# A change to a kernel

A Trainium2 kernel in raw Bass. Each change is traced through the code before it is run; then its result is given, and at the end why.

## The inputs

From the reference program:

~~~python
kernel_name = 'mk_vit_tower_d1_tok_img256_r4_2e78d6'
~~~

The reference program's inputs, by name, type and shape:

~~~text
x: float32 [4, 64, 64, 64]
L0_tok_qkv_w: float32 [192, 64]
L0_tok_qkv_b: float32 [192]
L0_tok_proj_w: float32 [64, 64]
L0_tok_proj_b: float32 [64]
L0_attn_norm_w: float32 [64]
L0_attn_in_proj_w: float32 [256, 64]
L0_attn_conv_w: float32 [128, 1, 4]
L0_attn_conv_b: float32 [128]
L0_attn_A_log: float32 [128, 16]
L0_attn_projB_w: float32 [16, 128]
L0_attn_projC_w: float32 [16, 128]
L0_attn_projDelta_w: float32 [128, 128]
L0_attn_projDelta_b: float32 [128]
L0_attn_D: float32 [128]
L0_attn_out_proj_w: float32 [64, 128]
L0_ffn_router_w1: float32 [64, 32]
L0_ffn_router_b1: float32 [32]
L0_ffn_router_w2: float32 [32, 6]
L0_ffn_router_b2: float32 [6]
L0_ffn_expert_w1: float32 [6, 64, 64]
L0_ffn_expert_b1: float32 [6, 64]
L0_ffn_expert_w2: float32 [6, 64, 64]
L0_ffn_expert_b2: float32 [6, 64]
L0_ffn_expert_w3: float32 [6, 64, 64]
L0_ffn_expert_b3: float32 [6, 64]
~~~

## The kernel

This version passes the check below. Parts that the changes do not touch are left out, as marked.

~~~python
from contextlib import ExitStack
import numpy as np
import concourse.bass as bass
from concourse import mybir
F32 = mybir.dt.float32
F32R = mybir.dt.float32r
ALU = mybir.AluOpType
ACT = mybir.ActivationFunctionType
X_AXIS = mybir.AxisListType.X
B, IMG, C = 4, 64, 64
HEADS, HD, WIN = 8, 8, 8
L = IMG * IMG
CH = 1024
NCH = B * L // CH
PER_IMAGE = L // CH
BAND = 512
NW = IMG // WIN
# ... lines 18 to 20 left out
E, EP, RH = 6, 3, 32
LN_EPS = 1e-5
RMS_EPS = 1.1920929e-07
SCALE = HD ** -0.5
KEPT = [("ident", 128), ("wq", 128), ("wq2", 128), ("wk", 128), ("wk2", 128), ("wv", 128), ("bias_qk", 4),
        ("cos", 64), ("sin", 64), ("wp", 128), ("conv_b", 1), ("delta_b", 1),
# ... lines 27 to 36 stand in the diff
    for name, n in plan:
        out[name] = (at, at + n)
        at += n
    return out, at
# ... lines 41 to 46 stand in the diff
A_USES += [(f"T{_w}", 1) for _w in range(NW)] + [("oT", 0), ("proj", 1)]
# ... lines 48 to 57 stand in the diff
class Signal:
    def __init__(self, sem, per):
        self.sem, self.per = sem, per
    def at(self, chunk, k):
        value = chunk * self.per + k
        return max(value, 0) if isinstance(value, int) else value
class Use:
    def __init__(self, bank, filled, drained, index):
        self.bank, self.index = bank, index
        self.fills, self.drains = filled, drained
        self.filled, self.drained = filled.sem, drained.sem
    def opens(self, chunk):
        return self.drains.at(chunk, self.index)
    def full(self, chunk):
        return self.fills.at(chunk, self.index + 1)
    def empty(self, chunk):
        return self.drains.at(chunk, self.index + 1)
def tower(nc, x, packed, select, out):
    with ExitStack() as ctx:
        def sb(name, shape, dt=F32):
            return ctx.enter_context(nc.sbuf_tensor(name, shape, dt))
        def sem(name):
            return ctx.enter_context(nc.semaphore(name))
        def sig(name, per):
            return Signal(sem(name), per)
        psum = [ctx.enter_context(nc.psum_tensor(f"bank{i}", [128, 512], F32)) for i in range(8)]
        decay_ps, b_ps, y_ps = psum[0:2], psum[2], psum[3]
        def bank_uses(stage, uses, first):
            count = [sum(b == bank for _, b in uses) for bank in range(max(b for _, b in uses) + 1)]
            signals = [(Signal(sem(f"{stage}_filled{b}"), n), Signal(sem(f"{stage}_drained{b}"), n))
                       for b, n in enumerate(count)]
            return {name: Use(psum[first + b], *signals[b], [n for n, x in uses if x == b].index(name))
                    for name, b in uses}
# ... lines 91 to 101 stand in the diff
        a_neg = sb("a_neg", [128, NU])
        h_bias = sb("h_bias", [128, C])
        rw2_2 = sb("rw2_2", [2 * RH, 2 * E])
        rb1_2 = sb("rb1_2", [2 * RH, 1])
        xin = sb("xin", [128, 8, C])
        xT = sb("xT", [128, NW * 64])
        rot = sb("rot", [128, 4, 512])
        q_diag = sb("q_diag", [128, NW, 128])
# ... lines 110 to 115 stand in the diff
        att = sb("att", [128, NW, C])
        attT = xT
        hid = sb("hid", [128, NW, C])
        cen = sb("cen", [128, NW, C])
        sq = sb("sq", [128, NW, C])
# ... lines 121 to 131 left out
        hc = sb("hc", [128, 8, BAND])
        state = sb("state", [128, NU])
        y_gated = sb("y_gated", [128, NW, 2, 64])
        h1 = sb("h1", [128, NW, C])
        fcen = sb("fcen", [128, NW, C])
        fsq = sb("fsq", [128, NW, C])
        fn = fsq
        st_f = sb("st_f", [128, 20, NW])
        rt = sb("rt", [128, 14, NW, E])
# ... lines 141 to 154 stand in the diff
            lo2, hi2 = lo + a, hi if b is None else lo + b
            if lo >= N_KEPT:
                return once[:, lo2 - N_KEPT:hi2 - N_KEPT]
            return wts[:, lo2:hi2]
        def rows(name, n, a=0, b=None):
            return col(name, a, b)[0:n]
        loaded, staged, placed = sem("loaded"), sem("staged"), sem("placed")
# ... lines 162 to 167 stand in the diff
        ln1_dve = sig("ln1_dve", 16)
        ln1_act = sig("ln1_act", 5)
        ln1_pool = sig("ln1_pool", 4)
        tail_kept = sig("tail_kept", 1)
# ... lines 172 to 189 left out
        route_dve = sig("route_dve", 25)
# ... lines 191 to 193 left out
        def past(k):
            return not isinstance(k, int) or k >= 0
# ... lines 196 to 198 left out
        def has(k):
            return not isinstance(k, int) or 0 <= k < NCH
# ... lines 201 to 215 left out
        def _(sp):
# ... lines 217 to 234 left out
            def heads(k, first, last):
                if first == 0:
                    sp.wait_ge(roped.sem, roped.at(k, 1))
                for i in range(first, last):
                    half, h = i // HEADS, i % HEADS
# ... lines 240 to 242 left out
            def queries(k):
                sp.wait_ge(roped.sem, roped.at(k, 2))
# ... lines 245 to 248 left out
            def keep(k, which):
                dram, src, done = ((delta_dram, delta, 3), (xdel_dram, xdel, 4))[which]
                sp.wait_ge(soft_pool.sem, soft_pool.at(k, done))
                sp.dma_start(dram[bass.ts(k, DI), :], src[:, :]).then_inc(kept.sem, 16)
            def store(k, first, last):
                if first == 0:
                    sp.wait_ge(F["out"].drained, F["out"].empty(k))
                for i in range(first, last):
                    par, r = i // WIN, i % WIN
                    dst = out[bass.ts(k * 2 + par, WIN), :, :].rearrange("i (w j) h -> i j w h", w=NW)
                    sp.dma_start(dst[r], res[8 * i:8 * i + 8, :, :]).then_inc(stored.sem, 16)
            def body(c, odd):
                for n in range(SLOTS):
                    far = ahead(c, n, 5)
                    if far:
                        spread_delta(*far)
# ... lines 265 to 272 stand in the diff
                        if 16 <= n < 21:
                            heads(c + 3, 3 * (n - 16), 16 if n == 20 else 3 * (n - 15))
                        if n == 21:
                            queries(c + 3)
                    if has(c + 1):
                        if n == 20:
                            keep(c + 1, 0)
                        if n == 22:
                            keep(c + 1, 1)
# ... lines 282 to 299 stand in the diff
        def _(pe):
            ident = col("ident")
            def turn(to, src, unit, waits):
# ... lines 303 to 305 left out
            def spread_b(k, q, h):
# ... lines 307 to 310 left out
                pe.matmul(b_ps[:, :], col("wb"), xz[:, q, h, :], start=True, stop=True).then_inc(b_full.sem, 1)
            def collect(k, q, quad):
# ... lines 313 to 317 left out
                for g in range(4):
                    n = 4 * quad + g
                    pe.wait_ge(weighted.sem, weighted.at(k, n + 1))
                    last = pe.matmul(y_ps[32 * g:32 * g + 32, :], col("y_sel", 32 * i, 32 * i + 32), hc[:, n % 8, :],
                                     start=False, stop=True, skip_group_check=True)
                last.then_inc(y_quads.sem, 1)
            def fill(use, k):
                if use.index or past(k - 1):
                    pe.wait_ge(use.drained, use.opens(k))
            def attend(k, s):
                if s == 0:
# ... lines 329 to 331 left out
                    for i in range(8):
                        half, at = i // 4, 128 * (i % 4)
# ... lines 334 to 342 left out
                for v in range(2):
                    if s == 5 + v:
                        use = A[f"v{v}"]
                        fill(use, k)
                        for i in range(4):
                            w = 4 * v + i
                            for half in range(2):
                                last = pe.matmul(use.bank[64 * half:64 * half + 64, 128 * i:128 * i + 128],
# ... lines 351 to 358 left out
                if s == 30:
# ... lines 360 to 362 left out
                    for i in range(4):
                        last = pe.transpose(use.bank[:, 128 * i:128 * i + 128], att[:, 2 * i:2 * i + 2, :], ident)
                    last.then_inc(use.filled, 1)
                if s == 31:
                    use = A["proj"]
                    fill(use, k)
                    pe.wait_ge(A["oT"].drained, A["oT"].empty(k))
                    for i in range(4):
                        last = pe.matmul(use.bank[:, 128 * i:128 * i + 128], attT[:, 128 * i:128 * i + 128], col("wp"),
                                         start=True, stop=True)
                    last.then_inc(use.filled, 1)
# ... lines 374 to 378 left out
                pe.matmul(use.bank[:, :], q_diag[:, w, :], k_heads[:, w, :, :], start=True, stop=True)\
                  .then_inc(use.filled, 1)
# ... lines 381 to 395 stand in the diff
                    pe.wait_ge(A["v1"].drained, A["v1"].empty(k))
                    pe.wait_ge(A["v0"].drained, A["v0"].empty(k))
                pe.wait_ge(A[f"T{w}"].drained, A[f"T{w}"].empty(k))
                use = A[f"P{w}"]
                fill(use, k)
                for hp in range(4):
                    for par in range(2):
                        last = pe.matmul(use.bank[64 * par:64 * par + 64, 18 * hp:18 * hp + 18],
                                         probsT[:, w % 2, 128 * hp + 64 * par:128 * hp + 64 * par + 64],
                                         v_diag[:, w, 4 * par + hp, :], start=True, stop=True)
                last.then_inc(use.filled, 1)
            def prepare(k, q, n):
                for s, i2 in ((4, 0), (5, 1)):
                    if n == s:
# ... lines 410 to 412 left out
                        for i in range(4):
                            last = turn(use.bank[0:64, 128 * i:128 * i + 128], xn[:, 4 * i2 + i, :], ident, i == 0)
                        last.then_inc(use.filled, 1)
                for h in range(2):
# ... lines 417 to 424 left out
                    if n == 8 + h:
                        use = Bk[f"z{h}"]
                        fill(use, k)
                        pe.matmul(use.bank[:, :], z_w[:, :], xnT[:, 2 + at:2 + at + BAND], start=True, stop=True)\
                          .then_inc(use.filled, 1)
# ... lines 430 to 436 stand in the diff
                fill(use, k)
                pe.matmul(use.bank[:, :], col(wt), xz[:, q, h, :], start=True, stop=True).then_inc(use.filled, 1)
            def second(k, q, n):
                if n == 2:
                    if past(k - 2):
# ... lines 442 to 448 stand in the diff
                    for w in range(NW):
                        last = pe.matmul(use.bank[:, C * w:C * w + C], y_gated[:, w, :, :], col("w_out"),
                                         start=True, stop=True)
                    last.then_inc(use.filled, 1)
                if n == 12:
                    use = F["fT"]
                    fill(use, k)
                    pe.wait_ge(ln2_pool.sem, ln2_pool.at(k, 2))
                    for i in range(4):
                        last = pe.transpose(use.bank[:, 128 * i:128 * i + 128], fn[:, 2 * i:2 * i + 2, :], ident)
                    last.then_inc(use.filled, 1)
                if n == 13:
# ... lines 461 to 467 stand in the diff
                    for i in range(4):
# ... lines 469 to 571 stand in the diff
        def _(act):
            def tables(name):
                act.preload_act_table_set(name)
            def copy(out_, in_):
                return act.activation(out_, in_, ACT.Copy)
# ... lines 577 to 583 left out
            def values_out(k, s):
                if s in AT["P"]:
                    w = AT["P"].index(s)
                    use = A[f"P{w}"]
                    act.wait_ge(use.filled, use.full(k))
                    if w == 0 and past(k - 1):
                        act.wait_ge(att_ready.sem, att_ready.at(k - 1, 1))
                    copy(pv[:, w, :, :], use.bank[:, 0:72].rearrange("p (h c) -> p h c", h=HEADS)).then_inc(use.drained, 1)
            def attend(k, s):
                if s == 0:
                    use = A["xT"]
                    act.wait_ge(use.filled, use.full(k))
                    copy(xT[:, :].rearrange("p (w i j) -> p w i j", w=NW, i=WIN),
                         use.bank[:, :].rearrange("p (i w j) -> p w i j", w=NW, i=WIN)).then_inc(use.drained, 1)
                for v in range(2):
                    if s == 5 + v:
                        use = A[f"v{v}"]
                        act.wait_ge(use.filled, use.full(k))
                        for half in range(2):
                            p = slice(64 * half, 64 * half + 64)
                            last = copy(v_diag[p, 4 * v:4 * v + 4, :, 9 * half:9 * half + 8],
# ... lines 605 to 628 left out
            def prepare(k, q, n):
                for s, i2 in ((4, 0), (5, 1)):
                    if n == s:
# ... lines 632 to 635 left out
                        for par in range(2):
                            for half in range(2):
                                at = 2 + half + BAND * par
                                dst = xnT[64 * half:64 * half + 64, at:at + BAND].rearrange(
                                    "p (i w j) -> p w i j", i=8, w=8)[:, 4 * i2:4 * i2 + 4, :, :]
                                src = use.bank[0:64, :].rearrange("p (w a i j) -> p w a i j", w=4, a=2, i=8)[:, :, par, :, :]
                                last = copy(dst, src)
                        last.then_inc(use.drained, 1)
                for h in range(2):
# ... lines 645 to 651 left out
                    if n == 8 + h:
                        use = Bk[f"z{h}"]
                        act.wait_ge(use.filled, use.full(k))
                        copy(xz[:, q, 2 + h, :], use.bank[:, :]).then_inc(use.drained, 1)
                if n == 10:
                    tables("silu_and_others")
                    act.wait_ge(Bk["z1"].drained, Bk["z1"].empty(k))
                    act.activation(xz[:, q, :, :], xz[:, q, :, :], ACT.Silu).then_inc(silu_ready.sem, 1)
                    tables("natural_log_exp_and_others")
                for h in range(2):
                    if n == 11 + h:
                        use = Bk[f"d{h}"]
                        at = slice(BAND * h, BAND * h + BAND)
                        act.wait_ge(use.filled, use.full(k))
# ... lines 666 to 668 left out
                        act.activation(delta[:, at], use.bank[:, :], ACT.Relu, bias=col("delta_b"))
                        act.activation(ex_d[:, at], use.bank[:, :], ACT.Abs, bias=col("delta_b")).then_inc(use.drained, 1)
                if n == 13:
                    act.wait_ge(Bk["d1"].drained, Bk["d1"].empty(k))
# ... lines 673 to 679 stand in the diff
                    rep(k, "c1", 1)
            def rep(k, name, h):
                use = Bk[name]
                act.wait_ge(use.filled, use.full(k))
                if past(k - 1):
                    act.wait_ge(weighted.sem, weighted.at(k - 1, NU * h + NU))
                copy(c_rep[:, BAND * h:BAND * h + BAND], use.bank[:, :]).then_inc(use.drained, 1)
            def experts(k, n):
                if n == 6:
                    act.wait_ge(ln2_pool.sem, ln2_pool.at(k, 1))
                    act.activation(fsq[:, :, :], fcen[:, :, :], ACT.Square).then_inc(ln2_act.sem, 1)
                if n == 9:
                    inv_root(k, st_f, ln2_dve, (4, 3), ln2_act, (2, 4))
                if n == 12:
                    use = F["fT"]
                    act.wait_ge(use.filled, use.full(k))
                    copy(fT[:, :], use.bank[:, :]).then_inc(use.drained, 1)
                if n == 13:
# ... lines 698 to 704 stand in the diff
                if n == 18:
                    act.wait_ge(route_dve.sem, route_dve.at(k, 14))
                    act.activation(st_f[:, 14, :], st_f[:, 13, :], ACT.Exp).then_inc(route_act.sem, 1)
                if 24 <= n < 24 + 2 * EP:
                    i = n - 24
                    use = W[f"wb_{PAIRED[i]}"]
                    act.wait_ge(use.filled, use.full(k))
# ... lines 712 to 734 stand in the diff
                    if has(k):
                        values_out(k, s)
                    far = ahead(c, n, 2)
                    if far:
# ... lines 739 to 765 stand in the diff
            def refine(k, st, done, at, v, r0, dst, tmp):
                dve.tensor_tensor(st[:, tmp, :], st[:, r0, :], st[:, r0, :], ALU.mult).then_inc(done.sem, 1)
# ... lines 768 to 773 left out
                dve.tensor_tensor(st[:, dst, :], st[:, tmp, :], st[:, r0, :], ALU.mult).then_inc(done.sem, 1)
# ... lines 775 to 860 left out
                    dve.tensor_scalar(xnT[:, 0:3], xnT[:, CH:CH + 3], col("keep")[:, bass.ds(k, 1)], None, ALU.mult)\
# ... lines 862 to 867 left out
            def experts(k, q, n):
                st, done = st_f, ln2_dve
                if n == 5:
                    use = F["mo"]
                    dve.wait_ge(use.filled, use.full(k))
                    dve.wait_ge(ln1_pool.sem, ln1_pool.at(k, 4))
                    dve.tensor_tensor(h1[:, :, :], use.bank[:, :].rearrange("p (w h) -> p w h", w=NW), h_ln[:, q, :, :], ALU.add)\
                       .then_inc(use.drained, 1)
                    dve.wait_ge(F["mo"].drained, F["mo"].empty(k))
                    dve.tensor_reduce(st[:, 0, :], h1[:, :, :], X_AXIS, ALU.add).then_inc(done.sem, 1)
                    dve.wait_ge(done.sem, done.at(k, 1))
                    dve.tensor_scalar(st[:, 1, :], st[:, 0, :], 1.0 / C, None, ALU.mult).then_inc(done.sem, 1)
                if n == 8:
                    dve.wait_ge(ln2_act.sem, ln2_act.at(k, 1))
                    dve.tensor_reduce(st[:, 2, :], fsq[:, :, :], X_AXIS, ALU.add).then_inc(done.sem, 1)
                    dve.wait_ge(done.sem, done.at(k, 3))
                    dve.tensor_scalar(st[:, 3, :], st[:, 2, :], 1.0 / C, LN_EPS, ALU.mult, ALU.add).then_inc(done.sem, 1)
                if n == 10:
                    dve.wait_ge(ln2_act.sem, ln2_act.at(k, 3))
# ... lines 887 to 893 stand in the diff
                        dve.wait_ge(stored.sem, stored.at(k - 1, 256))
                    dve.tensor_tensor(res[:, :, :], use.bank[:, :].rearrange("p (w h) -> p w h", w=NW), h1[:, :, :],
                                      ALU.add).then_inc(use.drained, 1)
            def route(k, n):
# ... lines 898 to 903 left out
                if n == 15:
                    use = F["lg"]
                    dve.wait_ge(use.filled, use.full(k))
                    dve.tensor_tensor(rt[:, 0, :, :], use.bank[:, 0:NW * E].rearrange("p (w e) -> p w e", w=NW), rb2, ALU.add)\
                       .then_inc(use.drained, 1)
                    dve.wait_ge(F["lg"].drained, F["lg"].empty(k))
# ... lines 910 to 949 left out
                if n == 19:
# ... lines 951 to 960 left out
                    dve.tensor_copy(w_parts[:, :, 0, :], rt[:, 13, :, :]).then_inc(done.sem, 1)
# ... lines 962 to 964 left out
            def body(c, odd):
                for n in range(SLOTS):
# ... lines 967 to 974 left out
                            feed(*near)
                    if has(c - 1) and n == 2:
# ... lines 977 to 984 stand in the diff
                        attend(k, s)
                    if has(c + 2):
                        normalize(c + 2, n)
# ... lines 988 to 1011 stand in the diff
            def center(k, src, mean, dst, done):
                pool.tensor_tensor(dst[:, :, :], src[:, :, :], mean.unsqueeze(2).to_broadcast([128, NW, C]),
                                   ALU.subtract).then_inc(done.sem, 1)
            def scale(k, src, r, dst, done):
                pool.tensor_tensor(dst[:, :, :], src[:, :, :], r.unsqueeze(2).to_broadcast([128, NW, C]),
                                   ALU.mult).then_inc(done.sem, 1)
            def weigh(k, n):
                h, g = n // NU, group(n)
                pool.wait_ge(scanned.sem, scanned.at(k, n + 1))
                if n % NU == 0:
                    pool.wait_ge(Bk[f"c{h}"].drained, Bk[f"c{h}"].empty(k))
# ... lines 1023 to 1028 left out
                else:
                    pool.tensor_tensor(state[:, g:g + 1], hs[:, n % 4, BAND - 1:BAND],
                                       col("keep")[:, bass.ds(k + 1, 1)], ALU.mult).then_inc(stated.sem, 1)
# ... lines 1032 to 1073 left out
            def experts(k, n):
                if n == 5:
                    pool.wait_ge(ln2_dve.sem, ln2_dve.at(k, 2))
                    center(k, h1, st_f[:, 1, :], fcen, ln2_pool)
                if n == 11:
                    pool.wait_ge(ln2_dve.sem, ln2_dve.at(k, 8))
                    pool.wait_ge(ln2_pool.sem, ln2_pool.at(k, 1))
                    scale(k, fcen, st_f[:, 6, :], fn, ln2_pool)
                if 25 <= n < 25 + 2 * EP:
                    i = n - 25
                    j = PAIRED[i]
                    pool.wait_ge(W[f"wb_{j}"].drained, W[f"wb_{j}"].empty(k))
                    pool.tensor_tensor(ew[:, j, :], ew[:, j, :], wb[:, i % 2, :], ALU.mult).then_inc(weighed.sem, 1)
            def body(c, odd):
                for n in range(SLOTS):
# ... lines 1089 to 1091 left out
                    if has(c - 1):
                        experts(c - 1, n)
                    if has(k):
                        attend(k, s)
                    if has(c + 2):
# ... lines 1097 to 1113 stand in the diff
    s = np.zeros((128, N_SELECT), np.float32)
    def put(name, a, row=0, at=0):
        lo = COL[name][0] + at
        w[row:row + a.shape[0], lo:lo + a.shape[1]] = a
# ... lines 1118 to 1121 left out
    parts = [qkv[0:C], qkv[0:C][swap], qkv[C:2 * C], qkv[C:2 * C][swap]]
    biases = [qb[0:C], qb[0:C][swap], qb[C:2 * C], qb[C:2 * C][swap]]
    for half in range(2):
        at = 64 * half
# ... lines 1126 to 1146 left out
    for half in range(2):
# ... lines 1148 to 1184 left out
        for part in range(2):
# ... lines 1186 to 1195 left out
    packed, select = pack(v)
# ... lines 1197 to 1203 left out
~~~

## The check

Each version is built for the chip and then run in the instruction-level simulator with its race detector on. The run must end, and the outputs must be finite and agree with the reference within bounds. A version can fail by a data race, a semaphore race, a deadlock, NaN or inf, wrong values, a read of memory that it has not written, or a refusal by the build. The simulator fills memory that was never written with NaN and refuses most reads of bytes that still belong to an earlier tile.

## Change 1, to the kernel above

~~~diff
--- before.py
+++ after.py
@@ -27,10 +27,11 @@
         ("wdelta", 128), ("wb", 128), ("wc", 128), ("y_sel", 128),
         ("w_out", 64), ("rw1", 2 * RH), ("rb2", E), ("rev", E),
         ("ew1", 2 * EP * 128), ("eb1", EP), ("ew2", EP * 128), ("eb2", EP), ("ew3", EP * C),
-        ("eb3", NW * C), ("keep", NCH + 1)]
+        ("keep", NCH + 1)]
 ONCE = [("bv_rep", 128), ("wp_row", 64), ("normw", 1), ("conv_in", 128), ("conv_tap", 256), ("z_in", 128),
         ("d_skip", 1), ("a_log", NU), ("rb1", 1), ("rw2", E), ("headmask", 8)]
-PACKED = KEPT + ONCE
+APART = [("eb3", NW * C)]
+PACKED = KEPT + ONCE + APART
 SELECT = [("unit_sel", 8 * 128), ("w_sel", EP * 128)]
 def columns(plan):
     at, out = 0, {}
@@ -41,6 +42,7 @@
 COL, N_PACKED = columns(PACKED)
 SEL, N_SELECT = columns(SELECT)
 N_KEPT = sum(n for _, n in KEPT)
+N_ONCE = sum(n for _, n in ONCE)
 A_USES = [("xT", 0), ("k", 1), ("k2", 0), ("q", 1), ("q2", 0), ("v0", 0), ("v1", 1), ("S0", 0), ("S1", 0)]
 for _w in range(NW):
     A_USES += [(f"P{_w}", 0)] + ([(f"S{_w + 2}", 0)] if _w + 2 < NW else [])
@@ -48,10 +50,13 @@
 B_USES = [(n, 0) for n in ("n0", "n1", "conv0", "conv1", "z0", "z1", "d0", "d1", "c0", "c1")]
 PAIRED = (0, 3, 1, 4, 2, 5)
 W_USES = [(f"wb_{_j}", 0) for _j in PAIRED]
-EXPERTS_AT = {(16, False): "h2_0", (16, True): "h1_3", (17, False): "h2_3", (18, False): "h1_1", (19, False): "h2_1",
-              (20, False): "h1_4", (21, False): "h2_4", (21, True): "wT_0", (22, False): "h1_2", (22, True): "wT_1",
-              (23, False): "h2_2", (24, False): "h1_5", (25, False): "h2_5"}
-F_USES = [(n, 0) for n in ("mo", "fT", "r", "h1_0", "lg", *EXPERTS_AT.values(), "outT", "out")]
+G_USES = [(f"{_n}_{_e}", 0) for _e in range(EP) for _n in ("h1", "h2")]
+F_USES = [(n, 0) for n in ("mo", "fT", "r", "h1_0", "lg", "h2_0", "h1_1", "h2_1", "h1_2", "h2_2", "wT", "outT", "out")]
+LAYERS_PE = {(13, True): "h1_0", (16, False): "h2_0", (17, False): "h1_1", (18, True): "h2_1", (19, True): "h1_2",
+             (20, True): "h2_2"}
+LAYERS_ACT = {(14, False): ("h1_0", 0), (14, True): ("h1_0", 1), (16, True): ("h2_0", 0), (17, False): ("h2_0", 1),
+              (17, True): ("h1_1", 0), (18, False): ("h1_1", 1), (19, False): ("h2_1", 0), (19, True): ("h2_1", 1),
+              (20, False): ("h1_2", 0), (20, True): ("h1_2", 1), (21, False): ("h2_2", 0), (21, True): ("h2_2", 1)}
 SLOTS = 2 * NU
 AT = {"S": [9 + 2 * _w for _w in range(NW)], "max": [11 + 2 * _w for _w in range(NW)],
       "T": [12 + 2 * _w for _w in range(NW)], "P": [13 + 2 * _w for _w in range(NW)]}
@@ -91,11 +96,13 @@
         A = bank_uses("a", A_USES, 4)
         Bk = bank_uses("b", B_USES, 6)
         W = bank_uses("w", W_USES, 6)
+        G = bank_uses("g", G_USES, 6)
         F = bank_uses("f", F_USES, 7)
         delta_dram = nc.dram_tensor("delta_rows", (NCH * DI, CH), F32).ap()
         xdel_dram = nc.dram_tensor("xdel_rows", (NCH * DI, CH), F32).ap()
         wts = sb("wts", [128, N_KEPT])
-        w_sel = sb("w_sel", [2 * E, EP, 128], F32R)
+        w_sel = sb("w_sel", [4 * E, 2 * EP, 128], F32R)
+        ident_r = sb("ident_r", [128, 128], F32R)
         conv_w = sb("conv_w", [128, 2, 128])
         z_w = sb("z_w", [128, 128])
         d_diag = sb("d_diag", [128, 128])
@@ -110,6 +117,7 @@
         k_heads = sb("k_heads", [128, NW, HEADS, 64])
         v_diag = sb("v_diag", [128, NW, 8, 18])
         neg_max = sb("neg_max", [128, 2, HEADS])
+        shift = sb("shift", [128, 2, HEADS, 64], F32R)
         probsT = sb("probsT", [128, 2, 512])
         pv = sb("pv", [128, NW, HEADS, HD + 1])
         rec = sb("rec", [128, NW, HEADS])
@@ -141,14 +149,16 @@
         w_parts = sb("w_parts", [128, NW, 2, E], F32R)
         fT = sb("fT", [128, 512])
         rh = sb("rh", [2 * RH, 512])
-        wT = sb("wT", [2 * E, 2, 512], F32R)
-        eb3_2 = sb("eb3_2", [2 * E, C])
+        wT = sb("wT", [4 * E, 512], F32R)
+        eb3_2 = sb("eb3_2", [4 * E, 2, C])
+        ew3_x = sb("ew3_x", [128, EP * C])
+        eb2_x = sb("eb2_x", [128, EP])
         outT = sb("outT", [128, 512])
         e1 = sb("e1", [128, 2, 512])
         wb = e1
         ew = sb("ew", [128, 2 * EP, 512])
         res = sb("res", [128, NW, C])
-        staging = hc[:, 0, :]
+        staging = hc[:, 0:2, :].rearrange("p a b -> p (a b)")
         once = hc[:, 3:5, :].rearrange("p a b -> p (a b)")
         def col(name, a=0, b=None):
             lo, hi = COL[name]
@@ -162,6 +172,7 @@
         setup_pe, setup_act, setup_dve, setup_pool = sem("setup_pe"), sem("setup_act"), sem("setup_dve"), sem("setup_pool")
         x_in = sig("x_in", 16)
         roped = sig("roped", 2)
+        shift_ready = sig("shift_ready", NW)
         heads_in = sig("heads_in", 18 * 16)
         rec_ready = sig("rec_ready", 1)
         att_ready = sig("att_ready", 1)
@@ -265,8 +276,8 @@
                     far = ahead(c, n, 6)
                     if far:
                         spread_xdel(*far)
-                    if has(c - 2) and 2 <= n < 6:
-                        store(c - 2, 4 * (n - 2), 4 * (n - 1))
+                    if has(c - 2) and 4 <= n < 8:
+                        store(c - 2, 4 * (n - 4), 4 * (n - 3))
                     if has(c + 3):
                         if n == 8:
                             load(c + 3)
@@ -282,18 +293,32 @@
             lo, hi = COL["rw2"]
             bias = COL["rb1"][0]
             sp.dma_start(wts[:, :], packed[:, 0:N_KEPT]).then_inc(loaded, 16)
-            sp.dma_start(once[:, 0:N_PACKED - N_KEPT], packed[:, N_KEPT:N_PACKED]).then_inc(loaded, 16)
+            sp.dma_start(once[:, 0:N_ONCE], packed[:, N_KEPT:N_KEPT + N_ONCE]).then_inc(loaded, 16)
             at = SEL["w_sel"][0]
-            sp.dma_start(staging[0:2 * E, 0:EP * 128], select[0:2 * E, at:at + EP * 128]).then_inc(staged, 16)
+            src = select[0:2 * E, at:at + EP * 128]
+            sp.wait_ge(setup_pool, 1)
+            sp.dma_start(staging[0:2 * E, 0:EP * 128], src).then_inc(staged, 16)
+            dst = staging[2 * E:4 * E, EP * 128:2 * EP * 128].rearrange("p (e h c) -> p e h c", e=EP, h=2)
+            src = src.rearrange("p (e h c) -> p e h c", e=EP, h=2)
+            for half in range(2):
+                sp.dma_start(dst[:, :, half, :], src[:, :, 1 - half, :]).then_inc(staged, 16)
             for half in range(2):
                 p = slice(RH * half, RH * half + RH)
                 sp.dma_start(rb1_2[p, :], packed[0:RH, bias:bias + 1], allow_slow_non_contiguous=True).then_inc(placed, 16)
-            sp.wait_ge(setup_dve, 1)
+            sp.wait_ge(setup_dve, 2)
             for half in range(2):
                 p = slice(RH * half, RH * half + RH)
                 sp.dma_start(rw2_2[p, E * half:E * half + E], packed[0:RH, lo:hi]).then_inc(placed, 16)
                 b3 = COL["eb3"][0]
-                sp.dma_start(eb3_2[E * half:E * half + E, :], packed[0:E, b3:b3 + C]).then_inc(placed, 16)
+                for part in range(2):
+                    at = E * (2 * half + part)
+                    sp.dma_start(eb3_2[at:at + E, half, :], packed[0:E, b3:b3 + C]).then_inc(placed, 16)
+                p, other = slice(64 * half, 64 * half + 64), slice(64 - 64 * half, 128 - 64 * half)
+                lo, hi = COL["ew3"]
+                sp.dma_start(ew3_x[p, :], packed[other, lo:hi]).then_inc(placed, 16)
+                lo, hi = COL["eb2"]
+                sp.dma_start(eb2_x[p, :], packed[other, lo:hi], allow_slow_non_contiguous=True).then_inc(placed, 16)
+                lo, hi = COL["rw2"]
             run(sp, body)
             sp.wait_ge(stored.sem, stored.at(NCH - 1, 256))
         @block.tensor
@@ -381,15 +406,12 @@
             def turned(k, w):
                 use = A[f"T{w}"]
                 fill(use, k)
-                pe.wait_ge(A[f"S{w}"].drained, A[f"S{w}"].empty(k))
+                pe.wait_ge(shift_ready.sem, shift_ready.at(k, w + 1))
                 for hp in range(4):
                     at = slice(128 * hp, 128 * hp + 128)
                     pe.matmul(use.bank[:, at], k_heads[:, w, 2 * hp:2 * hp + 2, :], q_diag[:, w, :], start=True, stop=True)
-                    for half in range(2):
-                        h = 2 * hp + half
-                        last = pe.matmul(use.bank[64 * half:64 * half + 64, at],
-                                         neg_max[:, w % 2, h:h + 1].to_broadcast([128, 64]), ident,
-                                         start=False, stop=True, skip_group_check=True)
+                    last = pe.matmul(use.bank[:, at], shift[:, w % 2, 2 * hp:2 * hp + 2, :], ident_r[:, :],
+                                     start=False, stop=True, skip_group_check=True)
                 last.then_inc(use.filled, 1)
             def values(k, w):
                 if w == 0:
@@ -430,7 +452,9 @@
                     if n == 11 + h:
                         pe.wait_ge(silu_ready.sem, silu_ready.at(k, 1))
                         from_x(k, q, f"d{h}", "wdelta", h)
-                if n == 19:
+                if n == 22:
+                    if past(k - 2):
+                        pe.wait_ge(G["h2_2"].drained, G["h2_2"].empty(k - 2))
                     from_x(k, q, "c0", "wc", 0)
             def from_x(k, q, name, wt, h):
                 use = Bk[name]
@@ -442,7 +466,7 @@
                         pe.wait_ge(W["wb_5"].drained, W["wb_5"].empty(k - 2))
                     from_x(k, q, "c1", "wc", 1)
             def experts(k, n):
-                if n == 3:
+                if n == 4:
                     use = F["mo"]
                     fill(use, k)
                     pe.wait_ge(gated.sem, gated.at(k, 2))
@@ -461,7 +485,6 @@
                     use = F["r"]
                     fill(use, k)
                     pe.matmul(use.bank[0:2 * RH, :], col("rw1"), fT[:, :], start=True, stop=True).then_inc(use.filled, 1)
-                    layer1(k, 0)
                 if n == 14:
                     use = F["lg"]
                     fill(use, k)
@@ -469,103 +492,110 @@
                         last = pe.matmul(use.bank[:, 2 * E * i:2 * E * i + 2 * E], rh[:, 128 * i:128 * i + 128],
                                          rw2_2[:, :], start=True, stop=True)
                     last.then_inc(use.filled, 1)
-                if n == 26:
+                if n == 22:
+                    use = F["wT"]
+                    fill(use, k)
+                    pe.wait_ge(route_dve.sem, route_dve.at(k, 25))
+                    for i in range(4):
+                        last = pe.transpose(use.bank[0:4 * E, 128 * i:128 * i + 128],
+                                            w_parts[:, 2 * i:2 * i + 2, :, :].bitcast(F32), ident)
+                    last.then_inc(use.filled, 1)
+                if n == 25:
                     use = F["outT"]
                     fill(use, k)
                     for s in range(2):
-                        pe.matmul(use.bank[64 * s:64 * s + 64, :], eb3_2[:, :], wT[:, s, :].bitcast(F32),
+                        pe.matmul(use.bank[64 * s:64 * s + 64, :], eb3_2[:, s, :], wT[:, :].bitcast(F32),
                                   start=True, stop=True)
-                for e, slot in enumerate((26, 28, 30)):
+                for e, slot in enumerate((27, 29, 31)):
                     if n == slot:
                         layer3(k, e)
-                if n == SLOTS:
+                if n == SLOTS + 1:
                     use = F["out"]
                     fill(use, k)
                     for i in range(4):
                         last = pe.transpose(use.bank[:, 128 * i:128 * i + 128], outT[:, 128 * i:128 * i + 128], ident)
                     last.then_inc(use.filled, 1)
-            def layer(k, name):
-                what, j = name.split("_")
-                j = int(j)
-                if what == "h1":
-                    layer1(k, j)
-                if what == "h2":
-                    layer2(k, j)
-                if what == "wT":
-                    parts(k, j)
-            def parts(k, s):
-                use = F[f"wT_{s}"]
-                fill(use, k)
-                if s == 0:
-                    pe.wait_ge(route_dve.sem, route_dve.at(k, 25))
-                for i in range(4):
-                    last = pe.transpose(use.bank[0:2 * E, 128 * i:128 * i + 128],
-                                        w_parts[:, 2 * i + s, :, :].bitcast(F32), ident)
-                last.then_inc(use.filled, 1)
-            def weights(k, n, last_b):
+            def weights(k, n, before, chunk):
                 if 23 <= n < 23 + 2 * EP:
                     j = PAIRED[n - 23]
                     use = W[f"wb_{j}"]
                     fill(use, k)
-                    if n == 23 and last_b:
-                        name, chunk = last_b
-                        pe.wait_ge(Bk[name].drained, Bk[name].empty(chunk))
-                    pe.matmul(use.bank[:, :], w_sel[:, j % EP, :], wT[:, j // EP, :], start=True, stop=True)\
+                    if n == 23:
+                        pe.wait_ge(before.drained, before.empty(chunk))
+                    pe.matmul(use.bank[:, :], w_sel[:, j, :], wT[:, :], start=True, stop=True)\
                       .then_inc(use.filled, 1)
-            def layer1(k, j):
-                use = F[f"h1_{j}"]
-                fill(use, k)
-                at = 128 * j
-                pe.matmul(use.bank[:, :], col("ew1", at, at + 128), fT[:, :], start=True, stop=True)\
-                  .then_inc(use.filled, 1)
-            def layer2(k, j):
-                use = F[f"h2_{j}"]
-                fill(use, k)
-                at = 128 * (j % EP)
-                pe.matmul(use.bank[:, :], col("ew2", at, at + 128), e1[:, PAIRED.index(j) % 2, :], start=True, stop=True)\
-                  .then_inc(use.filled, 1)
+            def layers(k, n, late, before):
+                name = LAYERS_PE.get((n, late))
+                if name:
+                    what, e = name.split("_")
+                    if what == "h1":
+                        layer1(k, int(e), before)
+                    else:
+                        layer2(k, int(e))
+            def layer1(k, e, before):
+                uses = F[f"h1_{e}"], G[f"h1_{e}"]
+                for use in uses:
+                    fill(use, k)
+                if e == 0 and before:
+                    pe.wait_ge(before[0].drained, before[0].empty(before[1]))
+                for s, use in enumerate(uses):
+                    p, at = slice(64 * s, 64 * s + 64), 128 * (EP * s + e)
+                    pe.matmul(use.bank[:, :], col("ew1", at, at + 128)[p], fT[p, :], start=True, stop=True)\
+                      .then_inc(use.filled, 1)
+            def layer2(k, e):
+                uses = F[f"h2_{e}"], G[f"h2_{e}"]
+                for use in uses:
+                    fill(use, k)
+                pe.matmul(uses[0].bank[:, 0:8], col("ew2", 128 * e, 128 * e + 128), e1[:, 0, 0:8], start=True, stop=True)
+                for s, use in enumerate(uses):
+                    for par in range(2):
+                        p, to, at = slice(64 * par, 64 * par + 64), 64 * (par ^ s), 128 * e + 64 * par
+                        last = pe.matmul(use.bank[to:to + 64, :], col("ew2", at, at + 64)[p], e1[p, s, :],
+                                         start=True, stop=True)
+                    last.then_inc(use.filled, 1)
             def layer3(k, e):
                 use = F["outT"]
                 pe.wait_ge(weighed.sem, weighed.at(k, 2 * e + 2))
                 for s in range(2):
-                    last = pe.matmul(use.bank[64 * s:64 * s + 64, :], col("ew3", C * e, C * e + C), ew[:, EP * s + e, :],
+                    w3 = ew3_x[:, C * e:C * e + C] if s else col("ew3", C * e, C * e + C)
+                    last = pe.matmul(use.bank[64 * s:64 * s + 64, :], w3, ew[:, EP * s + e, :],
                                      start=False, stop=True, skip_group_check=True)
                 if e == EP - 1:
                     last.then_inc(use.filled, 1)
             def body(c, odd):
-                last_b = ("c0", c + 1) if has(c + 1) else ("c1", c) if has(c) else None
+                before_layers = ((Bk["d1"], c + 1) if has(c + 1) else (Bk["c1"], c) if has(c) else
+                                 (W["wb_5"], c - 2) if has(c - 2) else None)
+                before_weights = (Bk["c0"], c + 1) if has(c + 1) else (G["h2_2"], c - 1)
                 for n in range(SLOTS):
                     k, s = attention_at(c, n)
                     if has(c) and n == 14:
                         spread_b(c, odd, 1)
                     if has(c + 1) and n == 30:
                         spread_b(c + 1, 1 - odd, 0)
-                    if has(c - 2) and n == 0:
-                        experts(c - 2, SLOTS)
+                    if has(c - 2):
+                        experts(c - 2, SLOTS + n)
                     if has(c - 1) and n == 1:
                         collect(c - 1, 1 - odd, 7)
                     if has(c) and n % 4 == 1 and n >= 5:
                         collect(c, odd, (n - 5) // 4)
                     if has(c):
                         second(c, odd, n)
-                    if has(c - 1) and (n, False) in EXPERTS_AT:
-                        layer(c - 1, EXPERTS_AT[n, False])
                     if has(c - 1):
+                        layers(c - 1, n, False, before_layers)
                         experts(c - 1, n)
                     if has(c + 1):
                         prepare(c + 1, 1 - odd, n)
                     if has(k):
                         attend(k, s)
-                    if has(c - 1) and (n, True) in EXPERTS_AT:
-                        layer(c - 1, EXPERTS_AT[n, True])
                     if has(c - 1):
-                        weights(c - 1, n, last_b)
+                        layers(c - 1, n, True, before_layers)
+                        weights(c - 1, n, *before_weights)
             pe.wait_ge(loaded, 32)
             pe.matmul(y_ps[:, 0:C], rows("bv_rep", 65), rows("wp_row", 65), start=True, stop=True)\
               .then_inc(setup_pe, 1)
-            pe.wait_ge(placed, 96)
-            pe.wait_ge(setup_dve, 9)
-            pe.wait_ge(setup_pool, 6)
+            pe.wait_ge(placed, 192)
+            pe.wait_ge(setup_dve, 11)
+            pe.wait_ge(setup_pool, 7)
             pe.wait_ge(setup_act, 2)
             run(pe, body)
         @block.scalar
@@ -673,7 +703,7 @@
                     act.activation(ex_d[:, :], ex_d[:, :], ACT.Exp, scale=-1.0).then_inc(soft_act.sem, 1)
                     act.wait_ge(soft_act.sem, soft_act.at(k, 1))
                     act.activation(ln_d[:, :], ex_d[:, :], ACT.Ln, bias=1.0).then_inc(soft_act.sem, 1)
-                if n == 20:
+                if n == 22:
                     rep(k, "c0", 0)
             def second(k, n):
                 if n == 2:
@@ -698,7 +728,6 @@
                     use = F["r"]
                     act.wait_ge(use.filled, use.full(k))
                     act.activation(rh[:, :], use.bank[0:2 * RH, :], ACT.Relu, bias=rb1_2[:, :]).then_inc(use.drained, 1)
-                    layer(k, "h1_0")
                 if n == 15:
                     act.wait_ge(route_dve.sem, route_dve.at(k, 3))
                     act.activation(rt[:, 2, :, :], rt[:, 1, :, :], ACT.Exp).then_inc(route_act.sem, 1)
@@ -712,23 +741,32 @@
                     if i > 1 or past(k - 1):
                         act.wait_ge(weighed.sem, weighed.at(k, i - 1))
                     copy(wb[:, i % 2, :], use.bank[:, :]).then_inc(use.drained, 1)
-                if n == 31:
+                if n == 22:
+                    use = F["wT"]
+                    act.wait_ge(use.filled, use.full(k))
+                    copy(wT[:, :], use.bank[0:4 * E, :]).then_inc(use.drained, 1)
+                if n == SLOTS:
                     use = F["outT"]
                     act.wait_ge(use.filled, use.full(k))
                     copy(outT[:, :], use.bank[:, :]).then_inc(use.drained, 1)
-            def layer(k, name):
-                what, j = name.split("_")
-                j = int(j)
-                use, e = F[name], j % EP
-                act.wait_ge(use.filled, use.full(k))
-                if what == "h1":
-                    act.activation(e1[:, PAIRED.index(j) % 2, :], use.bank[:, :], ACT.Relu, bias=col("eb1", e, e + 1))\
-                       .then_inc(use.drained, 1)
-                if what == "h2":
-                    act.activation(ew[:, j, :], use.bank[:, :], ACT.Relu, bias=col("eb2", e, e + 1))\
-                       .then_inc(use.drained, 1)
-                if what == "wT":
-                    copy(wT[:, j, :], use.bank[0:2 * E, :]).then_inc(use.drained, 1)
+            def layers(k, n, late):
+                if (n, late) in LAYERS_ACT:
+                    name, s = LAYERS_ACT[n, late]
+                    what, e = name.split("_")
+                    e = int(e)
+                    use = (F, G)[s][name]
+                    act.wait_ge(use.filled, use.full(k))
+                    if what == "h1":
+                        act.activation(e1[:, s, :], use.bank[:, :], ACT.Relu, bias=col("eb1", e, e + 1)).then_inc(use.drained, 1)
+                    else:
+                        bias = eb2_x[:, e:e + 1] if s else col("eb2", e, e + 1)
+                        act.activation(ew[:, EP * s + e, :], use.bank[:, :], ACT.Relu, bias=bias).then_inc(use.drained, 1)
+            def shift_out(k, s):
+                if s in AT["max"]:
+                    w = AT["max"].index(s)
+                    act.wait_ge(A[f"S{w}"].drained, A[f"S{w}"].empty(k))
+                    copy(shift[:, w % 2, :, :], neg_max[:, w % 2, :].unsqueeze(2).to_broadcast([128, HEADS, 64]))\
+                        .then_inc(shift_ready.sem, 1)
             def body(c, odd):
                 for n in range(SLOTS):
                     k, s = attention_at(c, n)
@@ -739,27 +777,30 @@
                         decay(*far)
                     if has(c):
                         second(c, n)
-                    if has(c - 1) and (n, False) in EXPERTS_AT:
-                        layer(c - 1, EXPERTS_AT[n, False])
+                    if has(k):
+                        shift_out(k, s)
                     if has(c - 1):
+                        layers(c - 1, n, False)
                         experts(c - 1, n)
+                    if has(c - 2):
+                        experts(c - 2, SLOTS + n)
                     if has(c + 1):
                         prepare(c + 1, 1 - odd, n)
                     if has(k):
                         attend(k, s)
                     if has(c + 2):
                         normalize(c + 2, n)
-                    if has(c - 1) and (n, True) in EXPERTS_AT:
-                        layer(c - 1, EXPERTS_AT[n, True])
+                    if has(c - 1):
+                        layers(c - 1, n, True)
             act.wait_ge(loaded, 32)
             act.activation(a_neg[:, :], col("a_log"), ACT.Exp).then_inc(setup_act, 1)
             act.wait_ge(setup_act, 1)
             act.activation(a_neg[:, :], a_neg[:, :], ACT.Copy, scale=-1.0).then_inc(setup_act, 1)
             act.wait_ge(setup_act, 2)
             tables("natural_log_exp_and_others")
-            act.wait_ge(placed, 96)
-            act.wait_ge(setup_pool, 6)
-            act.wait_ge(setup_dve, 9)
+            act.wait_ge(placed, 192)
+            act.wait_ge(setup_pool, 7)
+            act.wait_ge(setup_dve, 11)
             run(act, body)
         @block.vector
         def _(dve):
@@ -887,7 +928,7 @@
                     refine(k, st_f, ln2_dve, 4, 3, 5, 6, 7)
                 if 15 <= n < 20:
                     route(k, n)
-                if n == SLOTS + 1:
+                if n == SLOTS + 3:
                     use = F["out"]
                     dve.wait_ge(use.filled, use.full(k))
                     if past(k - 1):
@@ -977,8 +1018,8 @@
                         gated_out(c - 1, 1 - odd, 1)
                     if has(c) and n == 19:
                         gated_out(c, odd, 0)
-                    if has(c - 2) and n == 1:
-                        experts(c - 2, odd, SLOTS + 1)
+                    if has(c - 2):
+                        experts(c - 2, odd, SLOTS + n)
                     if has(c + 1):
                         prepare(c + 1, n)
                     if has(k):
@@ -988,24 +1029,26 @@
                     if has(c - 1):
                         experts(c - 1, 1 - odd, n)
             dve.memset(rw2_2[:, :], 0.0).then_inc(setup_dve, 1)
+            dve.memset(eb3_2[:, :, :], 0.0).then_inc(setup_dve, 1)
             dve.memset(xnT[:, :], 0.0).then_inc(setup_dve, 1)
             dve.wait_ge(loaded, 32)
-            dve.wait_ge(staged, 16)
-            dve.tensor_copy(w_sel[:, :, :], staging[0:2 * E, 0:EP * 128].rearrange("p (a b) -> p a b", a=EP))\
+            dve.wait_ge(staged, 48)
+            dve.tensor_copy(w_sel[:, :, :], staging[0:4 * E, 0:2 * EP * 128].rearrange("p (a b) -> p a b", a=2 * EP))\
                .then_inc(setup_dve, 1)
+            dve.tensor_copy(ident_r[:, :], col("ident")).then_inc(setup_dve, 1)
             dve.tensor_scalar(d_diag[:, :], col("ident"), col("d_skip"), None, ALU.mult).then_inc(setup_dve, 1)
             dve.tensor_scalar(conv_w[:, 0, :], col("conv_in"), col("normw"), None, ALU.mult).then_inc(setup_dve, 1)
             dve.tensor_scalar(z_w[:, :], col("z_in"), col("normw"), None, ALU.mult).then_inc(setup_dve, 1)
-            dve.wait_ge(setup_dve, 5)
+            dve.wait_ge(setup_dve, 7)
             dve.tensor_tensor(conv_w[:, 1, :], conv_w[:, 0, :], col("conv_tap", 128, 256), ALU.mult)\
                .then_inc(setup_dve, 1)
-            dve.wait_ge(setup_dve, 7)
+            dve.wait_ge(setup_dve, 9)
             dve.tensor_tensor(conv_w[:, 0, :], conv_w[:, 0, :], col("conv_tap", 0, 128), ALU.mult)\
                .then_inc(setup_dve, 1)
             dve.wait_ge(setup_pe, 1)
             dve.tensor_copy(h_bias[:, :], y_ps[:, 0:C]).then_inc(setup_dve, 1)
-            dve.wait_ge(setup_dve, 9)
-            dve.wait_ge(setup_pool, 6)
+            dve.wait_ge(setup_dve, 11)
+            dve.wait_ge(setup_pool, 7)
             run(dve, body)
         @block.gpsimd
         def _(pool):
@@ -1097,17 +1140,18 @@
                         normalize(c + 2, n)
                     if has(c + 1):
                         prepare(c + 1, 1 - odd, n)
+            pool.memset(staging[0:4 * E, :], 0.0).then_inc(setup_pool, 1)
             pool.memset(q_diag[:, :, :], 0.0).then_inc(setup_pool, 1)
             pool.memset(v_diag[:, :, :, :], 0.0).then_inc(setup_pool, 1)
             pool.memset(k_heads[:, :, :, :], 0.0).then_inc(setup_pool, 1)
             for half in range(2):
-                pool.wait_ge(setup_pool, 2 + half)
+                pool.wait_ge(setup_pool, 3 + half)
                 pool.memset(v_diag[64 * half:64 * half + 64, :, :, 9 * half + 8:9 * half + 9], 1.0)\
                     .then_inc(setup_pool, 1)
-            pool.wait_ge(setup_pool, 5)
+            pool.wait_ge(setup_pool, 6)
             pool.memset(state[:, :], 0.0).then_inc(setup_pool, 1)
-            pool.wait_ge(setup_pool, 6)
-            pool.wait_ge(setup_dve, 9)
+            pool.wait_ge(setup_pool, 7)
+            pool.wait_ge(setup_dve, 11)
             run(pool, body)
 def pack(v):
     w = np.zeros((128, N_PACKED), np.float32)
~~~

### Trace

1. Hunks in order.
- `eb3` moves from `KEPT` to a new `APART`.
- `G_USES` is added, `F_USES` is shortened, and `LAYERS_PE` and `LAYERS_ACT` are added.
- `G` is put on bank 6. `w_sel` grows to 24 rows by 6 blocks, and `ident_r` is new.
- `shift` is new. `wT` becomes [24, 512], `eb3_2` becomes [24, 2, 64], and `ew3_x` and `eb2_x` are new. `staging` covers two hc rows.
- `shift_ready` is new, with 8 per chunk.
- SP: stores move to slots 4 to 7. Setup DMAs change for `staged` and `placed`.
- PE: `turned` uses `shift`, c0 moves to slot 22, and mo to 4. One `wT` use replaces two. outT moves to 25, layer3 to 27/29/31, and out to slot 1 of the body after. The layer functions and the `before` waits are rewritten.
- ACT: c0 moves to 22, the wT copy is at 22, the outT copy at SLOTS, and `shift_out` is added.
- DVE and Pool: the last add is at SLOTS+3, and setup counts change.

2. Packing. `once[:, 0:N_ONCE]` takes 128+64+1+128+256+128+1+16+1+6+8 = 737 columns, inside 1024. `eb3` is now read only by DMA from `packed[0:E, b3:b3+C]`, and `COL` still names it. In order.

3. Setup counts.
- Pool: staging 1, q_diag 2, v_diag 3, k_heads 4, two v_diag parts 6, state 7. `wait_ge(setup_pool, 3 + half)` covers the v_diag memset.
- DVE: rw2_2 1, eb3_2 2, xnT 3, w_sel 4, ident_r 5, d_diag 6, conv_w0 7, z_w 8, conv_w1 9, conv_w0 10, h_bias 11. The waits at 7, 9 and 11 match.
- `staged` gets 16+32 = 48. `placed` gets 32+2·(16+32+16+16) = 192.

Each wait agrees, and SP waits for the staging memset before its DMAs write over it.

4. Expert layout. Is the swap for s=1 consistent? `to = 64 * (par ^ s)` swaps the halves of h2. `eb2_x` and `ew3_x` take `other`, half 0 from partitions 64..127. `w_sel` rows 12..23 take `1 - half`. `eb3_2` writes rows 0, 6 into column block 0 and rows 12, 18 into block 1. The transpose of `w_parts[:, 2i:2i+2, :, :]` gives 24 rows ordered by window parity, part and expert. All agree, provided the packed ew2 is block diagonal; its packing lines are left out.

5. Row tiles in layer2. For s=0, rows 0-63 write partitions 0-63 of bank 7 and rows 64-127 write 64-127. The Trainium skill's TensorE and PSUM text measures the collision of row tiles in one bank × quadrant, and these quadrants are disjoint, although it also quotes a vendor warning about whole banks. This stays a small risk. The dummy matmul writes columns 0:8, which are then overwritten in issue order.

6. `shift`. Can ACT overwrite `shift[:, 0]` for w=2 while T0 reads it? ACT waits for `A["S2"]` drained. S2 follows P0 in bank 0's list, and P0 waited for T0 drained, hence filled. T0's matmuls are done. For neg_max, DVE's write for S2 follows S2 filled, hence T0, which waited for `shift_ready` at 1. Both buffers are protected. `shift` has the same value at out[64·half+m, n] as the old broadcast, and rounding it to F32R shifts a whole row alike.

7. Bank 6 in a middle body, c=5. c1(5) at slot 2 waits for wb_5(3). n0..d1 of 6 follow. h1_0(4) at slot 13 waits for d1(6). c0(6) at slot 22 waits for `G["h2_2"]` of 4. wb_0(4) at slot 23 waits for c0(6). The bank is handed over properly. At c=16, h1_0(15) waits for wb_5(14), also sound.

8. e1, wb and ew. The next chunk's h1_0 is filled after PE has waited for weighed 6 in layer3, so ACT's write to e1 follows Pool's last read of wb. ew is overwritten after h2 filled, which follows layer3 in PE order. No conflict appears.

9. wT, read after write. In the old code the parts ended with wT_1 at `(22, True)`, and `(23, False): "h2_2"` followed in bank 7 before `weights` at 23. Its `fill` waited for wT_1 drained. In the new `F_USES` the next use after `wT` is `outT` at slot 25, so that wait now comes after wb_0 and wb_3 at slots 23 and 24. What orders `w_sel[:, j, :], wT[:, :]` at slot 23?

10. Middle body again: `before_weights = (Bk["c0"], c + 1)`. ACT at slot 22 runs `experts(c - 1, n)`, which copies wT, and afterwards `prepare(c + 1, ...)`, which copies c0. The Trainium skill calls ACT's queue strict FIFO, and c0 drained comes from the later ACT instruction. So the wait for c0 drained covers the wT copy as the kernel counts such things.

11. Last bodies. NCH = 4·4096/1024 = 16. At c=15, `has(16)` is false, so the pair is `(G["h2_2"], 14)`. That drain is made by ACT at `(21, True)`, before the wT copy at slot 22. PE at slot 22 issues the wT transposes and increments `filled`. At slot 23 it does three things:
- `fill(W["wb_0"])` waits for W drained of chunk 13, long past.
- `before` waits for h2_2(14) drained, which is already met.
- The matmul reads wT.

Nothing waits for `F["wT"].drained`.

12. Might another PE wait between cover it? `collect` runs at 21 and 25. `second` acts at n == 2. `spread_b` runs at 14 and 30. `prepare(16)` is absent. `attend` depends on `attention_at`, whose lines are left out. Heads are being loaded for c+3 in slots 16 to 20, so attention runs at least a chunk ahead, and at c=15 no such chunk exists. The body at c=16 has even less: only layers, experts and weights of 15, plus the tail of 14.

13. The result at c=16: ACT waits for wT filled and then writes wT [24, 512], while PE, having just issued the transposes, streams wT for wb_0(15) and then wb_3(15). No semaphore joins the copy to the read. PE could read chunk 14's weights or a mixture. The copy's write and the matmul's read are unordered on every schedule.

14. Remaining places. ACT copies outT at slot 0 of the next body and PE's `out` is at slot 1. DVE adds at 3 and SP stores from 4. The order is consistent, and no cyclic wait was found. SBUF growth is about 3 KB net; the total cannot be formed from the printed lines.

15. Weighing. The setup counts and bank 6 hold. The missing wait on the wT copy at c=15 and c=16 is certain from the printed lines. Wrong values would be its consequence, but the detector should meet the unordered access first. The layer2 row tiles rank below it. The forecast is a data race on `wT` between the ACT copy and the PE matmul of wb_0.

Verdict before the run: it fails with a data race (chance of passing: 6 in 100).

### Result

The version failed with a data race.

~~~text
RaceCondition: Single-core race (core 0)
WRITE(wT) without proper synchronization with prior op READ(wT) which is PE instruction #4488, but this WRITE is only synchronized with PE instructions through #4487.
Prior Instruction I-5939 :  PE Matmult wait:S[g_drained0]>=90 out=[dt.float32@bank6_set:[[512, 128], [1, 512]]] in=[dt.float32r@wT_set:[[512, 24], [1, 512]], dt.float32r@w_sel_set:[[768, 24], [1, 128]]] start_tensor_calc=True stop_tensor_calc=True tile_size=(32, 128) tile_position=(0, 0)  update:S[w_filled0]++1
Current Instruction I-8651 : ACT Activation wait:S[f_filled0]>=193 out=[dt.float32r@wT_set:[[512, 24], [1, 512]]] in=[dt.float32@bank7_set:[[512, 24], [1, 512]], 0, 1, 0] func=ActivationFunctionType.Copy  update:S[f_drained0]++1
~~~

## Trying a fix

Step 11 found it. PE's read waits for `g_drained0` 90 = 14·6+6, `h2_2` of chunk 14; ACT's copy waits for `f_filled0` 193 = 14·13+11, `wT` of chunk 14. PE #4488 is `wb_0`; only the `wT` drain can order it after that copy.

~~~diff
--- before.py
+++ after.py
@@ -523,4 +523,5 @@
                     if n == 23:
                         pe.wait_ge(before.drained, before.empty(chunk))
+                        pe.wait_ge(F["wT"].drained, F["wT"].empty(k))
                     pe.matmul(use.bank[:, :], w_sel[:, j, :], wT[:, :], start=True, stop=True)\
                       .then_inc(use.filled, 1)
~~~

The first weight matmul of each chunk now follows that chunk's copy into `wT`, and PE's program order carries the wait to the other five. No cycle arises: ACT makes the copy at slot 22 from transposes PE has already issued. The bank 6 wait stays. Later increments of `f_drained0` need `outT`, which PE fills after this wait. What remains is values that the race hid, chiefly the unprinted packing of `ew2`; that weighs little. Chance of passing: 90 in 100.

The patched version passed the check.

The run confirms that the added wait closes the race and that no later fault stops the check; it was not run on a chip. It cures the fault. In bodies with a chunk c+1 it adds nothing, since c0's drain already follows the copy, so it gives up no part of the change. "only the `wT` drain" in the cause is too strict: a later ACT drain would serve too, as c0's does.

## Why change 1 failed

Engines run in parallel and synchronize only through semaphores, as the Trainium skill's "Trainium Architecture — The Big Picture" states. A cross-engine read therefore needs a wait, direct or through a chain of other waits, on its producer or on something ordered after it. Before the change, `h2_2` followed `wT_1` in bank 7, and its `fill` waited for that drain in slot 23, ahead of `weights` in the same slot. A chip would be harmed too: the matmul could read the previous chunk's weights.

The trace in hindsight. The forecast before the run was right, and step 11 decided it.

Step 13 is false where it says that `wb_0(15)` and then `wb_3(15)` race and "No semaphore joins the copy to the read". That holds for `wb_0` alone. The `fill` of `wb_3` has index 1 and waits for 6k+1, the drain of `wb_0`, which ACT makes at slot 24, after the `wT` copy. Step 13 places the fault at c=16; the run stopped one body earlier, and the same fallback serves both.

Step 11 goes too far where it calls the wait for h2_2(14) "already met". The `fill` of `wT` covers bank 7's `h2_2` drain, at `(21, False)`, and bank 6's comes later, at `(21, True)`. Either way that wait does not cover the copy. Step 12 lists `spread_b` at 30, which does not run at c=15, since `has(16)` is false. Its "only" for c=16 leaves out `collect(c - 1, 1 - odd, 7)`, which runs at slot 1, before the copy, and so orders nothing here.

Step 12 rested on the left-out `attention_at` and `attend`, so step 15's "certain from the printed lines" goes too far; the message settles that nothing there ordered the pair. Step 4 left the packing of ew2 open and step 5 the row tiles. The patched version's pass finds no wrong values, but settles nothing about row tiles on a chip.

To carry over. When a wait on one use stands in for another buffer's completion by queue order, check each fallback of that wait, such as the one for the last bodies here: the substitute must be signalled after the write it is meant to cover.
